# A change to a kernel

A Trainium2 kernel in Tile. Each change is traced through the code before it is run; then its result is given, and at the end why.

## The inputs

The reference program's inputs, by name, type and shape:

~~~text
x: float32 [4, 512, 256]
ctx_768: float32 [4, 64, 192]
L0_xattn_Wq: float32 [256, 256]
L0_xattn_bq: float32 [256]
L0_xattn_Wk: float32 [192, 256]
L0_xattn_bk: float32 [256]
L0_xattn_Wv: float32 [192, 256]
L0_xattn_bv: float32 [256]
L0_xattn_Wo: float32 [256, 256]
L0_xattn_bo: float32 [256]
L0_xattn_ln_g: float32 [256]
L0_xattn_ln_b: float32 [256]
L0_xattn_W1: float32 [256, 1024]
L0_xattn_b1: float32 [1024]
L0_xattn_W2: float32 [1024, 256]
L0_xattn_b2: float32 [256]
L1_xattn_Wq1: float32 [256, 1024]
L1_xattn_Wk1: float32 [256, 1024]
L1_xattn_Wv1: float32 [256, 1024]
L1_xattn_Wo1: float32 [1024, 256]
L1_xattn_bo1: float32 [256]
L1_xattn_Wq2: float32 [256, 1024]
L1_xattn_Wk2: float32 [192, 1024]
L1_xattn_Wv2: float32 [192, 1024]
L1_xattn_Wo2: float32 [1024, 256]
L1_xattn_bo2: float32 [256]
L1_xattn_Wp: float32 [256, 2048]
L1_xattn_bp: float32 [2048]
L1_xattn_Wf: float32 [1024, 256]
L1_xattn_bf: float32 [256]
L1_xattn_g1: float32 [256]
L1_xattn_b1: float32 [256]
L1_xattn_g2: float32 [256]
L1_xattn_b2: float32 [256]
L1_xattn_g3: float32 [256]
L1_xattn_b3: float32 [256]
L2_xattn_pre_w1: float32 [192, 256]
L2_xattn_pre_w2: float32 [256, 256]
L2_xattn_norm_w: float32 [4, 256]
L2_xattn_in_proj_w: float32 [4, 1024, 256]
L2_xattn_conv_w: float32 [4, 512, 4]
L2_xattn_conv_b: float32 [4, 512]
L2_xattn_x_proj_w: float32 [4, 48, 512]
L2_xattn_dt_proj_w: float32 [4, 512, 16]
L2_xattn_dt_proj_b: float32 [4, 512]
L2_xattn_A_log: float32 [4, 512, 16]
L2_xattn_D_param: float32 [4, 512]
L2_xattn_out_proj_w: float32 [4, 256, 512]
L2_xattn_final_norm_w: float32 [256]
L3_xattn_ln1_g: float32 [256]
L3_xattn_ln1_b: float32 [256]
L3_xattn_ln2_g: float32 [256]
L3_xattn_ln2_b: float32 [256]
L3_xattn_ln3_g: float32 [256]
L3_xattn_ln3_b: float32 [256]
L3_xattn_sa_wq: float32 [256, 256]
L3_xattn_sa_bq: float32 [256]
L3_xattn_sa_wk: float32 [256, 256]
L3_xattn_sa_bk: float32 [256]
L3_xattn_sa_wv: float32 [256, 256]
L3_xattn_sa_bv: float32 [256]
L3_xattn_sa_wo: float32 [256, 256]
L3_xattn_sa_bo: float32 [256]
L3_xattn_ca_wq: float32 [256, 256]
L3_xattn_ca_bq: float32 [256]
L3_xattn_ca_wk: float32 [256, 192]
L3_xattn_ca_bk: float32 [256]
L3_xattn_ca_wv: float32 [256, 192]
L3_xattn_ca_bv: float32 [256]
L3_xattn_ca_wo: float32 [256, 256]
L3_xattn_ca_bo: float32 [256]
L3_xattn_mlp_w1: float32 [1024, 256]
L3_xattn_mlp_b1: float32 [1024]
L3_xattn_mlp_w2: float32 [256, 1024]
L3_xattn_mlp_b2: float32 [256]
~~~

## The kernel

This version passes the check below. Parts that the changes do not touch are left out, as marked.

~~~python
from contextlib import ExitStack
import concourse.bass as bass
import concourse.tile as tile
from concourse import mybir
from concourse.masks import make_identity
from concourse._compat import with_exitstack
F32 = mybir.dt.float32
AF = mybir.ActivationFunctionType
ALU = mybir.AluOpType
AX = mybir.AxisListType
PSUM = bass.MemoryType.PSUM
DRAM = bass.MemoryType.DRAM
P = 128
B = 4
# ... lines 15 to 18 left out
DC = D // P
# ... lines 20 to 25 left out
EC = E // P
# ... lines 27 to 31 left out
_COLS = [
    ("l0_bq", 2), ("l0_bk", 2), ("l0_g", 2), ("l0_b", 2), ("l0_b1", 8),
    ("l1_g1", 2), ("l1_b1", 2), ("l1_g2", 2), ("l1_b2", 2), ("l1_g3", 2), ("l1_b3", 2), ("l1_bp", 16),
# ... lines 35 to 46 left out
_ROWS = ["l0_bv", "l0_bo", "l0_b2", "l1_bo1", "l1_bo2", "l1_bf", "l2_fw", "l3_bv", "l3_bo", "l3_cbv", "l3_cbo", "l3_mb2"]
_ROW = {name: i for i, name in enumerate(_ROWS)}
class Pieces:
    def __init__(self):
        self.queues = [[], [], []]
        self.front, self.prep, self.fill = self.queues
        self.norms, self.pend = [], []
        self.side, self.aside, self.busy = None, [], False
    def evict(self, norms=1):
        for ev, ps in self.pend:
            ev(ps)
        self.pend.clear()
        for _ in range(norms):
            if self.norms and next(self.norms[0], 0) == 0:
                self.norms.pop(0)
    def go_on(self, n):
        for _ in range(n):
            if self.side and next(self.side, 0) == 0:
                self.side = None
    def besides(self, psum, place, side):
        self.psum, self.place, self.side = psum, place, side
        return self
    def work_aside(self, n=1):
        for _ in range(min(n, len(self.aside))):
            mm, ev = self.aside.pop(0)
            tag, bufs = self.place
            self.pend.append((ev, mm(self.psum.tile([P, T], F32, name="ps_side", tag=tag, bufs=bufs))))
    def work(self, n=1, fill=1):
        for _ in range(n):
# ... lines 76 to 80 left out
            mm, ev, _ = q.pop(0)
            self.pend.append((ev, mm()))
    def until(self, ok):
        for _ in range(200):
            if ok():
                return
            self.evict()
# ... lines 88 to 90 left out
    def empty(self):
        return not (any(self.queues) or self.norms or self.pend or self.aside)
# ... lines 93 to 95 left out
def kernel_body(ctx: ExitStack, tc: tile.TileContext, t: dict, out: bass.AP):
    nc = tc.nc
    keep = ctx.enter_context(tc.tile_pool(name="keep", bufs=1))
# ... lines 99 to 109 left out
        at = _COL[name][0] + i
        return cols[:, at : at + n]
    def row(pool, name):
        r = pool.tile([P, D], F32, name=f"row_{name}")
        nc.scalar.dma_start(out=r, in_=t["rows"][_ROW[name]].partition_broadcast(P))
        return r
# ... lines 116 to 120 left out
    def affine(dst, src, mul=None, add=None):
# ... lines 122 to 131 left out
        else:
            nc.scalar.activation(
                dst, src, AF.Identity, scale=1.0 if mul is None else mul, bias=0.0 if add is None else add
# ... lines 135 to 155 left out
    def transposed(pool, psum, src, name, g=None, bb=None):
# ... lines 157 to 163 left out
    def ln_T(pool, psum, src, stats, b, g, bb):
# ... lines 165 to 171 left out
        return transposed(pool, psum, xn, "hT", g, bb)
# ... lines 173 to 176 left out
    def cross_kv(pool, psum, Wk, Wv, hd, bk=None, bv=None):
# ... lines 178 to 270 left out
    def prefix_pass(pool, tmp, dram, store, A, far, h63, tail, to):
        xi, zs, dt, dtx = (store[:, i * 4 * PT : (i + 1) * 4 * PT].rearrange("p (m t) -> p m t", m=EC) for i in range(4))
        def by_pe(*pairs):
            done = []
            def on(mm, ev):
# ... lines 276 to 278 left out
                def ev_on(ps):
                    ev(ps)
                    done.append(1)
                return mm_on, ev_on
            to().aside.extend(on(mm, ev) for mm, ev in pairs)
# ... lines 284 to 316 left out
        for l in range(L):
# ... lines 318 to 408 left out
            def sizes(m0):
# ... lines 410 to 418 left out
                def ev(ps):
                    for m in range(m0, m0 + 2):
                        nc.scalar.activation(
# ... lines 422 to 424 left out
                            bias=col("l2_dtb", l * EC + m),
# ... lines 426 to 444 left out
                hbs[i] = hb = tmp().tile([P, 2, PT], F32, name="phb", tag="phb", bufs=4)
# ... lines 446 to 465 left out
                    ys[m] = pool.tile([P, 2, PT], F32, name="py", tag="py", bufs=1)
# ... lines 467 to 479 left out
            if not more:
                to().side = None
# ... lines 482 to 500 left out
            if more:
                for _ in range(3):
# ... lines 503 to 517 left out
    def norm(pool, src, b, xns, bias=None, key=None, tag="xn", lag=1):
        mv = pool.tile([P, TPB, 2], F32, name="ln_mv", tag="ln_mv", bufs=3)
        rstd = pool.tile([P, TPB], F32, name="ln_rstd", tag="ln_rstd", bufs=3)
        for j in range(TPB):
            st = pool.tile([P, 6], F32, name="ln_st", tag="ln_st", bufs=4)
            nc.vector.bn_stats(out=st, in_=src[:, b * TPB + j, :])
            nc.vector.bn_aggr(out=mv[:, j, :], in_=st)
            yield
        nc.vector.tensor_scalar(rstd, mv[:, :, 1], EPS, None, ALU.add)
        nc.gpsimd.tensor_tensor(rstd, rstd, mhalf, ALU.pow)
        for _ in range(lag):
            yield
        xn = src if tag is None else pool.tile([P, TPB, D], F32, name=tag, tag=tag)
        for j in range(TPB):
            i = b * TPB + j
            nc.vector.tensor_scalar(
                xn[:, j, :], src[:, i, :], mv[:, j, 0:1], rstd[:, j : j + 1], ALU.subtract, ALU.mult
            )
            if bias is not None:
                add_bias(src, bias, i)
            if j == TPB - 1:
                xns[b if key is None else key] = xn
            yield
    def features(pool, psum, xns, hTs, b, c, ln, tag="hT"):
        def mm():
            if c == 0:
                hTs[b, 0] = pool.tile([P, DC, T], F32, name=tag, tag=tag)
            ps = psum.tile([P, T], F32, name="ps_tr", tag="pt", bufs=2)
            for j in range(TPB):
                nc.tensor.transpose(ps[:, j * P : (j + 1) * P], xns[b][:, j, c * P : (c + 1) * P], ident)
            return ps
        def ev(ps):
            if ln is None:
                nc.vector.tensor_copy(hTs[b, 0][:, c, :], ps)
            else:
                nc.vector.tensor_scalar(
                    hTs[b, 0][:, c, :], ps, col(ln[0], c), col(ln[1], c), ALU.mult, ALU.add
                )
            if c == DC - 1:
                hTs[b, 1] = True
        return mm, ev, lambda: b in xns
    def cross_stage(X, pool, psum, Kbd, Vbd, Wq, bq, Wo, W1, b1, W2, ln_q, ln_f, bias_q, bias_f, store=None, side=None, g_tiles=None):
        xns, hTs, xf, hF, qTs, pTs, ATs, outs, gTs = {}, {}, {}, {}, {}, {}, {}, {}, {}
        todo = Pieces()
        if side:
            side(todo.besides, psum, ("mi", 3))
        at = {"wo": 0, "ff": 0}
        def project(b, c):
            def mm():
                ps = psum.tile([P, T], F32, name="ps_q", tag="mi", bufs=3)
                matmul_k(ps, [(Wq[:, k, c * P : (c + 1) * P], hTs[b, 0][:, k, :]) for k in range(DC)])
# ... lines 569 to 574 left out
            return mm, ev, lambda: (b, 1) in hTs
        def queries(b):
            if ln_q is None:
                xns[b] = X[:, b * TPB : (b + 1) * TPB, :]
            todo.prep.extend(features(pool, psum, xns, hTs, b, c, ln_q) for c in range(DC))
            todo.prep.extend(project(b, c) for c in range(DC))
        def out(g, jj):
# ... lines 582 to 587 left out
            def ev(ps):
# ... lines 589 to 598 left out
                if j == TPB - 1:
                    if ln_q is None:
                        xb, n0 = outs[b], 0
                        todo.norms.append(norm(pool, xb, 0, xf, key=b, tag=None))
                    else:
                        todo.norms.append(norm(pool, X, b, xf, bias_f, tag="xf"))
                    todo.prep.extend(features(pool, psum, xf, hF, b, c, ln_f, "hF") for c in range(DC))
            return mm, ev, lambda: g in ATs
        def half(b):
            todo.until(lambda: (b, 1) in hF and at["ff"] == b)
            if g_tiles is None:
                g = pool.tile([P, FF // P, T], F32, name="gT", tag="gT")
                gTs[b] = [g[:, f, :] for f in range(FF // P)]
            else:
                gTs[b] = [g.rearrange("p c (f t) -> p (c f) t", t=T)[:, f, :] for g in g_tiles for f in range(4)]
            for f in range(FF // P):
                ps = psum.tile([P, T], F32, name="ps_f", tag="mi", bufs=3)
                matmul_k(ps, [(W1[:, c, f * P : (f + 1) * P], hF[b, 0][:, c, :]) for c in range(DC)])
                nc.scalar.activation(gTs[b][f], ps, AF.Gelu, bias=col(b1, f))
                if f % 2 == 0:
                    todo.evict(2)
                    todo.work_aside()
                    todo.go_on(1)
            todo.fill.extend(second(b, j) for j in range(TPB))
        def second(b, j):
            i = b * TPB + j
            def mm():
                ps = psum.tile([P, T], F32, name="ps_w2", tag="mi", bufs=3)
                matmul_k(ps[:, :D], [(gTs[b][f][:, j * P : (j + 1) * P], W2[:, f, :]) for f in range(FF // P)])
# ... lines 628 to 671 left out
        def through_values(g):
# ... lines 673 to 687 left out
            todo.front.extend(out(g, jj) for jj in range(2))
        with tc.manual_schedule():
            if ln_q is not None:
                for _ in norm(pool, X, 0, xns, bias_q):
                    pass
            queries(0)
            for i in range(NT + 3):
                b, j = divmod(i, TPB)
                if i < NT and j == 0:
                    if b >= 2:
                        half(b - 2)
                    if b < B - 1:
                        if ln_q is not None:
                            todo.norms.append(norm(pool, X, b + 1, xns, bias_q))
                        queries(b + 1)
                todo.evict(0)
# ... lines 704 to 710 left out
                todo.evict(3)
# ... lines 712 to 719 left out
            while todo.aside or todo.pend:
                todo.work_aside()
                todo.evict(0)
            assert todo.empty()
    def self_stage(X, pool, psum, wide, project, values, Wo, ln, bias, at_end=None, side=None):
# ... lines 725 to 731 left out
        qs, ks, Vs, xns, hTs, pTs, ATs = {}, {}, {}, {}, {}, {}, {}
        todo, pv = Pieces(), []
        if side:
            side(todo.besides, psum, ("pt", 2))
        front, prep, norms = todo.front, todo.prep, todo.norms
        evict, work, until = todo.evict, todo.work, todo.until
        at = {"chunk": -1, "pv": 0, "wo": 0}
        def projected(n, m, k):
            b, g = divmod(n, G)
            name, to = (("q", qs), ("k", ks))[k]
            def mm():
                ps = psum.tile([P, T], F32, name=f"ps_{name}", tag="mi", bufs=1)
                project(ps, k, 4 * g + m, hTs[b, 0])
# ... lines 745 to 749 left out
            return mm, ev, lambda: (b, 1) in hTs and at["chunk"] > 4 * n + m - 6
        def value(n, j):
            b, g = divmod(n, G)
            def mm():
                ps = psum.tile([P, T], F32, name="ps_v", tag="mi", bufs=1)
                values(ps, n, j, hTs[b, 0])
# ... lines 756 to 760 left out
            return mm, ev, lambda: (b, 1) in hTs and at["pv"] >= n - 1
# ... lines 762 to 774 left out
        def begin(n):
            b, g = divmod(n, G)
            if g == 0:
                prep.extend(features(pool, psum, xns, hTs, b, c, ln) for c in range(DC))
            prep.extend(projected(n, 0, k) for k in range(2))
            prep.extend(value(n, j) for j in range(TPB))
            prep.extend(projected(n, m, k) for m in range(1, 4) for k in range(2))
# ... lines 782 to 798 left out
        def softmaxed(k):
# ... lines 800 to 803 left out
            for h in range(2):
# ... lines 805 to 807 left out
                for x in range(2):
                    y = 2 * h + x
                    pr = prs[k, y] = pool.tile([P, T], F32, name="pr", tag="pr", bufs=6)
                    nc.scalar.activation(
                        pr, ps[:, x, :], AF.Exp, bias=nm[:, x : x + 1], accum_out=rs[:, y : y + 1]
# ... lines 813 to 830 left out
        def through_values(n_c):
            for _ in range(min(n_c, len(pv))):
# ... lines 833 to 852 left out
        def finish(c):
# ... lines 854 to 875 left out
            if m == 3:
                at["pv"] = n + 1
                front.extend(projected_out(n, j) for j in range(TPB))
        with tc.manual_schedule():
            for _ in norm(pool, X, 0, xns, bias):
                pass
# ... lines 882 to 884 left out
            for k in range(K + 4):
                n, r = divmod(k, SPG)
                if k < K and r == 0:
                    if n < NG - 1:
                        begin(n + 1)
                    elif at_end:
                        prep.append((lambda: None, lambda ps: at_end(), None))
                    if n % G == 0 and n // G < B - 1:
                        norms.append(norm(pool, X, n // G + 1, xns, bias, lag=6 if side else 1))
                evict()
# ... lines 895 to 904 left out
                if wide:
                    work()
                    evict(0)
                todo.go_on(1)
                through_values(lead // 2)
                evict(0)
# ... lines 911 to 914 left out
                evict()
# ... lines 916 to 920 left out
                evict(0)
                work()
                if back and (wide or (k - 1) % 2 == 1):
                    c, r1 = divmod(k - 1, spc)
                    hc = 2 * c + combos(k - 1)[0][0] // 2
                    pv.extend((hc, t4) for t4 in range(TPB))
            until(lambda: at["wo"] == NG)
            while todo.side or todo.aside or todo.pend:
                todo.work_aside()
                evict()
                todo.go_on(1)
            assert todo.empty() and not pv
    def project_T(psum, dst, W, hT, scale=None, bias=None, m0=0):
        for m in range(0, dst.shape[1], 2):
            ps = psum.tile([P, 2, T], F32, name="ps_q", tag="big")
            for k in range(2):
                at = (m0 + m + k) * P
                matmul_k(ps[:, k, :], [(W[:, c, at : at + P], hT[:, c, :]) for c in range(DC)])
            if bias is None:
                affine(dst[:, m : m + 2, :], ps, scale)
            else:
                for k in range(2):
                    b_col = col(bias, m0 + m + k)
                    if scale is None:
                        nc.vector.tensor_scalar(dst[:, m + k, :], ps[:, k, :], b_col, None, ALU.add)
                    else:
                        nc.vector.tensor_scalar(dst[:, m + k, :], ps[:, k, :], b_col, scale, ALU.add, ALU.mult)
    def add_bias(x_res, bias, i):
        nc.gpsimd.tensor_add(x_res[:, i, :], x_res[:, i, :], bias)
    def layer0(X, w8, side):
        with ExitStack() as st:
            wp = st.enter_context(tc.tile_pool(name="w0", bufs=1))
            pool = st.enter_context(tc.tile_pool(name="a0", bufs=1))
            Wkv = pool.tile([P, 2, 2, D], F32, name="Wkv", tag="hF")
            for k, name in enumerate(("L0_Wk", "L0_Wv")):
                nc.sync.dma_start(out=Wkv[:CP, k], in_=t[name].rearrange("(c p) n -> p c n", p=CP))
            Wk, Wv = Wkv[:CP, 0], Wkv[:CP, 1]
            Wq = load_w(wp, "L0_Wq", [P, DC, D])
            for b in range(B):
                nc.sync.dma_start(
                    out=X[:, b * TPB : (b + 1) * TPB, :],
                    in_=t["x"][b].rearrange("(j p) d -> p j d", p=P),
                )
            Wo = load_w(wp, "L0_Wo", [P, DC, D])
            W1 = load_w(w8, "L0_W1", [P, DC, FF], tag="w8")
            W2 = load_w(w8, "L0_W2", [P, FF // P, D], tag="w8")
            g_tiles = [w8.tile([P, DC, FF], F32, name="g0", tag="w8") for _ in range(2)]
            bv, bo, b2 = (row(wp, n) for n in ("l0_bv", "l0_bo", "l0_b2"))
            with tc.tile_pool(name="ps0k", bufs=2, space=PSUM) as psum:
                Kbd, Vbd = cross_kv(pool, psum, Wk, Wv, 16, "l0_bk", bv)
            with tc.tile_pool(name="ps0", bufs=1, space=PSUM) as psum:
                cross_stage(
                    X, pool, psum, Kbd, Vbd, Wq, "l0_bq", Wo, W1, "l0_b1", W2,
                    None, ("l0_g", "l0_b"), bo, b2, side=side, g_tiles=g_tiles,
                )
    def layer1(X, wp, w, ws, side, res):
        with ExitStack() as st:
            pool = st.enter_context(tc.tile_pool(name="a1s", bufs=1))
            psum = st.enter_context(tc.tile_pool(name="ps1s", bufs=1, space=PSUM))
            bo1 = row(pool, "l1_bo1")
            def project(ps, k, m, hT, to=None):
                if hT is not None:
                    W = w[("Wq1", "Wk1")[k]]
                    matmul_k(ps, [(W[:, c, m * P : (m + 1) * P], hT[:, c, :]) for c in range(DC)])
                else:
                    nc.scalar.activation(to, ps, AF.Identity, scale=1.0 if k else 0.125)
            def values(ps, n, j, hT, V=None):
                g = n % 2
                if hT is not None:
                    matmul_k(
                        ps, [(hT[:, c, j * P : (j + 1) * P], w["Wv1"][:, c, g * T : (g + 1) * T]) for c in range(DC)]
                    )
                    return None
                if j == 0:
                    V = pool.tile([P, TPB, T], F32, name="V", tag="V", bufs=2)
                affine(V[:, j, :], ps)
                return V
            def at_end():
                for n in ("Wk2", "Wv2"):
                    w[n] = load_l1(wp, n)
            self_stage(X, pool, psum, True, project, values, w["Wo1"], ("l1_g1", "l1_b1"), bo1, at_end=at_end, side=side)
        side.close()
        with ExitStack() as st:
            wp2 = ws.enter_context(tc.tile_pool(name="w8b", bufs=3))
            for n in ("Wq2", "Wo2", "Wf"):
# ... lines 1006 to 1011 stand in the diff
            Kbd, Vbd = cross_kv(pool, psum, w["Wk2"], w["Wv2"], 64)
            stats = ln_stats(pool, X, 0)
            for b in range(B):
                hT = ln_T(pool, psum, X, stats, b, "l1_g2", "l1_b2")
                if b < B - 1:
                    stats = ln_stats(pool, X, b + 1)
                for i in range(b * TPB, (b + 1) * TPB):
                    add_bias(X, bo2, i)
                qT = pool.tile([P, 8, T], F32, name="qT", tag="qT")
                project_T(psum, qT, w["Wq2"], hT, 0.125)
                for j in range(0, TPB, 2):
# ... lines 1023 to 1034 stand in the diff
            def mm():
                ps = psum.tile([P, T], F32, name="ps_w2", tag="o", bufs=2)
                matmul_k(
                    ps[:, :D], [(gTs[b][:, f, j * P : (j + 1) * P], w["Wf"][:, f, :]) for f in range(FF // P)]
                )
                return ps
            def ev(ps):
                nc.vector.tensor_add(X[:, i, :], ps[:, :D], X[:, i, :])
            return mm, ev, None
        def result(b, c):
            def mm():
                ps = psum.tile([P, T], F32, name="ps_tr", tag="pt", bufs=2)
                for j in range(TPB):
                    nc.tensor.transpose(ps[:, j * P : (j + 1) * P], X[:, b * TPB + j, c * P : (c + 1) * P], ident)
                return ps
            def ev(ps):
                if c:
                    nc.vector.tensor_copy(hT[:, c, b, :], ps)
                else:
# ... lines 1054 to 1066 stand in the diff
                gT = gTs[b] = pool.tile([P, FF // P, T], F32, name="gT", tag="gT", bufs=2)
                for f in range(FF // P):
                    ps = psum.tile([P, 2, T], F32, name="ps_f", tag="big", bufs=2)
                    for k, n in ((1, "Wpg"), (0, "Wpa")):
                        matmul_k(
                            ps[:, k, :],
                            [(w[n][:, c, f * P : (f + 1) * P], hTs[b, 0][:, c, :]) for c in range(DC)],
                        )
                    ge = pool.tile([P, T], F32, name="ge", tag="ge", bufs=2)
# ... lines 1076 to 1084 stand in the diff
                if b >= B - 2:
                    for b1 in range(B - 1) if b == B - 2 else (b,):
                        todo.fill.extend(result(b1, c) for c in range(DC))
            while not todo.empty():
                todo.work(1)
                todo.evict()
    def load_l1(wp, n):
        if n in ("Wk2", "Wv2"):
            return load_w(wp, f"L1_{n}", [CP, 2, FF], CP, tag="w8")
        if n in ("Wo1", "Wo2", "Wf"):
            return load_w(wp, f"L1_{n}", [P, FF // P, D], tag="w8")
        if n in ("Wpa", "Wpg"):
            half = 0 if n == "Wpa" else FF
            return load_w(wp, f"L1_{n}", [P, DC, FF], src=t["L1_Wp"][:, half : half + FF], tag="w8")
        return load_w(wp, f"L1_{n}", [P, DC, FF], tag="w8")
    def softplus(dst, src, bias):
        nc.scalar.activation(dst, src, AF.Softplus, bias=bias)
    def layer2(hT, A, far, h63, tail, X, fw, wl, late):
        with ExitStack() as st:
            pool = st.enter_context(tc.tile_pool(name="a2", bufs=1))
            dram = st.enter_context(tc.tile_pool(name="scr", bufs=3, space=DRAM))
            psum = st.enter_context(tc.tile_pool(name="ps2", bufs=1, space=PSUM))
            NU = L * B
            PS = 2 * (NS // 2)
            US = 2 * PS
            FS = 10
            banks = [0, 1]
            held = {}
            def bank(name="m"):
                k = banks.pop(0)
                tl = psum.tile([P, T], F32, name=f"ps_{name}", tag=f"m{k}", bufs=1)
                held[id(tl)] = k, tl
                return tl
            wants = []
            def need(n, rank):
                me = (rank, n)
                while len(banks) < n + sum(k for r, k in wants if r < rank):
                    if me not in wants:
                        wants.append(me)
                    yield
                if me in wants:
                    wants.remove(me)
            def done(*tiles):
                banks.extend(held.pop(id(tl))[0] for tl in tiles)
            def load_layer(l):
                w = {
                    "x": load_w(wl, "inx", [P, DC, E], src=t["L2_in"][l][:, :E], tag="inx"),
                    "xp": load_w(wl, "xp", [P, EC, NX], src=t["L2_xp"][l], tag="xp", bufs=2),
                }
                w["dg"] = wl.tile([P, EC, 4, P], F32, name="w_dg", tag="dg")
                w["dD"] = wl.tile([P, EC, P], F32, name="w_dD", tag="dD", bufs=2)
                return w
            def load_late(l, w):
                w["z"] = load_w(wl, "inz", [P, DC, E], src=t["L2_in"][l][:, E:], tag="inz")
            units = [{} for _ in range(NU)]
            weights = {}
            def front(n):
                l, b = divmod(n, B)
                q = units[n]
                if b == 0:
                    weights[l] = load_layer(l)
                w = q["w"] = weights[l]
                h = hT[:, :, b, :]
                while n > 1 and not units[n - 2].get("hn_read"):
                    yield
                hn = q["hn"] = pool.tile([P, DC, T], F32, name="hn", tag="hn", bufs=2)
                nc.scalar.activation(hn, h, AF.Square)
                yield
                yield
                yield from need(1, 3)
                ps = bank("r")
                for i in range(TPB):
                    matmul_k(ps[:, i : i + 1], [(hn[:, c, i * P : (i + 1) * P], mean_w) for c in range(DC)])
                yield
                yield
                rstd = pool.tile([P, TPB], F32, name="rstd", tag="rstd")
                nc.vector.tensor_scalar(rstd, ps[:, :TPB], EPS, None, ALU.add)
                done(ps)
                if b == 0:
                    for m in range(EC):
# ... lines 1165 to 1198 left out
                def biased(m, cv):
                    nc.scalar.activation(xi[:, m, :], cv, AF.Identity, bias=col("l2_cb", l * EC + m))
# ... lines 1201 to 1219 left out
                to_silu.append(xi)
# ... lines 1221 to 1241 left out
                for _ in range(6 if n > 1 else 3):
# ... lines 1243 to 1247 left out
                for _ in range(3):
                    yield
                q["fronted"] = True
            def step(n, pair):
# ... lines 1252 to 1258 left out
                for i, m in enumerate(ms):
# ... lines 1260 to 1263 left out
                    nc.scalar.activation(dt2[:, i, :], ps, AF.Identity, bias=col("l2_dtb", l * EC + m))
# ... lines 1265 to 1272 left out
                for i, m in enumerate(ms):
# ... lines 1274 to 1288 left out
                    got.append((dt, dtx, h0))
                    yield
            def gate(n):
# ... lines 1292 to 1306 left out
                to_silu.append(zs)
            def gated(n, pair):
# ... lines 1309 to 1326 left out
                for c in range(DC):
# ... lines 1328 to 1333 left out
                    h = hT[:, c, b, :]
# ... lines 1335 to 1337 left out
            def tokens(b):
# ... lines 1339 to 1341 left out
                for j in range(0, TPB, 2):
                    yield from need(1, 1)
                    ps = bank("tk")
                    for k in range(2):
                        for c in range(DC):
                            nc.tensor.transpose(
                                ps[:, (2 * k + c) * P : (2 * k + c + 1) * P],
                                hT[:, c, b, (j + k) * P : (j + k + 1) * P],
# ... lines 1350 to 1362 left out
                for _ in range(4 if b < B - 1 else 1):
# ... lines 1364 to 1375 left out
            def maps(i, k):
                n, pair, s2, _ = where(i)
# ... lines 1378 to 1467 left out
            last = NU * US + 32
            active = []
            ready = [False]
            with tc.manual_schedule():
                for i in range(first, last):
# ... lines 1473 to 1475 left out
                    if 0 <= n < NU and r == 0:
                        starts.append(step(n, 1))
                    if 0 <= n < NU and r == LAG + 1:
                        starts.append(gate(n))
                    if r == PS and 0 <= n + 1 < NU:
                        starts.append(step(n + 1, 0))
                    if i in (first, first + 8) or 0 <= n < NU - 2 and r == FS:
                        active.append(front(0 if i == first else 1 if i < 0 else n + 2))
                    if (NU - B + 1) * US <= i < NU * US and r == 20:
                        active.append(tokens(n - 1 - (NU - B)))
                    if i == NU * US + 2:
                        active.append(tokens(B - 1))
# ... lines 1488 to 1534 left out
    def layer3(X, wa):
        with ExitStack() as st:
            wp = st.enter_context(tc.tile_pool(name="w3", bufs=1))
# ... lines 1538 to 1543 left out
            bv, bo, cbv, cbo, mb2 = (row(wp, n) for n in ("l3_bv", "l3_bo", "l3_cbv", "l3_cbo", "l3_mb2"))
            with tc.tile_pool(name="a3s", bufs=1) as pool, tc.tile_pool(name="ps3s", bufs=1, space=PSUM) as psum:
# ... lines 1546 to 1548 left out
                def project(ps, k, m, hT, to=None):
                    if hT is not None:
                        matmul_k(ps, [(wa["qk"[k]][:, c, m * P : (m + 1) * P], hT[:, c, :]) for c in range(DC)])
# ... lines 1552 to 1555 left out
                def values(ps, n, j, hT, V=None):
                    if hT is not None:
                        matmul_k(ps[:, :D], [(hT[:, c, j * P : (j + 1) * P], wa["v"][:, c, :]) for c in range(DC)])
# ... lines 1559 to 1567 left out
            with tc.tile_pool(name="a3c", bufs=1) as pool:
                with tc.tile_pool(name="ps3k", bufs=2, space=PSUM) as psum:
# ... lines 1570 to 1572 left out
                with tc.tile_pool(name="ps3c", bufs=1, space=PSUM) as psum:
# ... lines 1574 to 1577 left out
    hT_pool = ctx.enter_context(tc.tile_pool(name="hT_pool", bufs=1))
    hT = hT_pool.tile([P, DC, B, T], F32, name="hT_res")
# ... lines 1580 to 1587 left out
    class Beside:
        def __init__(self, stack):
            self.stack = stack
            self.pool = stack.enter_context(tc.tile_pool(name="pre", bufs=1))
            self.tmp = self.pool
            self.now = None
            store = hT.rearrange("p c b t -> p (c b t)")
# ... lines 1595 to 1601 left out
        def last(self, pool, n):
            self.tmp = pool
            for _ in range(n):
                if next(self.steps, 0) == 0:
                    return
    with ExitStack() as st:
        predram = st.enter_context(tc.tile_pool(name="prescr", bufs=2, space=DRAM))
        wp = st.enter_context(tc.tile_pool(name="w8", bufs=4))
        xp = st.enter_context(tc.tile_pool(name="X1", bufs=1))
        X = xp.tile([P, NT, D], F32, name="X")
        side = Beside(st.enter_context(ExitStack()))
        layer0(X, wp, side)
        w = {n: load_l1(wp, n) for n in ("Wq1", "Wk1", "Wv1", "Wo1")}
        layer1(X, wp, w, st, side, hT)
    with ExitStack() as st:
        xp = st.enter_context(tc.tile_pool(name="X3", bufs=1))
        X = xp.tile([P, NT, D], F32, name="X")
        fw = row(xp, "l2_fw")
        wl = st.enter_context(tc.tile_pool(name="w2", bufs=1))
# ... lines 1621 to 1628 left out
        layer2(hT, A, far[:, 0:1], h63, tail, X, fw, wl, late)
        layer3(X, wa)
def _layout(a):
# ... lines 1632 to 1639 left out
    c = {
# ... lines 1641 to 1643 left out
        "l1_g3": vec(l1["g3"]), "l1_b3": vec(l1["b3"]), "l1_bp": vec(l1["bp"]),
# ... lines 1645 to 1654 left out
    r = {
        "l0_bv": l0["bv"], "l0_bo": l0["bo"], "l0_b2": l0["b2"], "l1_bo1": l1["bo1"], "l1_bo2": l1["bo2"],
        "l1_bf": l1["bf"], "l2_fw": l2["final_norm_w"], "l3_bv": l3["sa_bv"], "l3_bo": l3["sa_bo"],
# ... lines 1658 to 1660 left out
    o = {
        "x": a["x"],
        "cols": np.concatenate([c[n] for n, _ in _COLS], axis=1),
# ... lines 1664 to 1690 left out
~~~

## The check

Each version is built for the chip and then run in the instruction-level simulator with its race detector on. The run must end, and the outputs must be finite and agree with the reference within bounds. A version can fail by a data race, a semaphore race, a deadlock, NaN or inf, wrong values, a read of memory that it has not written, or a refusal by the build. The simulator fills memory that was never written with NaN and refuses most reads of bytes that still belong to an earlier tile. Tile gives a tile its slot at its first write; tiles of one tag take their slots in the order in which the code first writes them, while other ready work may be reordered; a deadlock over slots is found when the kernel is built.

## Change 1, to the kernel above

~~~diff
--- before.py
+++ after.py
@@ -1006,6 +1006,8 @@
                 w[n] = load_l1(wp2, n)
             for n in ("Wpa", "Wpg"):
                 w[n] = load_l1(wp, n)
+            pn = ws.enter_context(tc.tile_pool(name="a1n", bufs=1))
+            bf, xns = row(pn, "l1_bf"), {}
             pool = st.enter_context(tc.tile_pool(name="a1c", bufs=1))
             psum = st.enter_context(tc.tile_pool(name="ps1c", bufs=2, space=PSUM))
             bo2 = row(pool, "l1_bo2")
@@ -1023,12 +1025,15 @@
                     cross_group(
                         pool, psum, qT, j, b, Kbd, Vbd, 64, w["Wo2"], lambda i: X[:, i, :], lambda i: X[:, i, :]
                     )
+                if b == B - 2:
+                    for _ in norm(pn, X, 0, xns, bf):
+                        pass
         with ExitStack() as st:
             pool = st.enter_context(tc.tile_pool(name="a1f", bufs=1))
             psum = st.enter_context(tc.tile_pool(name="ps1f", bufs=1, space=PSUM))
-            gated_stage(X, pool, psum, w, row(pool, "l1_bf"), side, res)
-    def gated_stage(X, pool, psum, w, bias, side, hT):
-        xns, hTs, gTs = {}, {}, {}
+            gated_stage(X, pool, pn, psum, w, xns, bf, side, res)
+    def gated_stage(X, pool, pn, psum, w, xns, bias, side, hT):
+        hTs, gTs = {}, {}
         todo = Pieces()
         def second(b, j):
             i = b * TPB + j
@@ -1054,13 +1059,11 @@
                     nc.scalar.copy(hT[:, c, b, :], ps)
             return mm, ev, None
         with tc.manual_schedule():
-            for _ in norm(pool, X, 0, xns, bias):
-                pass
             todo.prep.extend(features(pool, psum, xns, hTs, 0, c, ("l1_g3", "l1_b3")) for c in range(DC))
             for b in range(B):
                 todo.until(lambda: (b, 1) in hTs)
                 if b < B - 1:
-                    todo.norms.append(norm(pool, X, b + 1, xns, bias))
+                    todo.norms.append(norm(pn, X, b + 1, xns, bias))
                     todo.prep.extend(
                         features(pool, psum, xns, hTs, b + 1, c, ("l1_g3", "l1_b3")) for c in range(DC)
                     )
@@ -1076,9 +1079,9 @@
                     nc.scalar.activation(ge, ps[:, 1, :], AF.Gelu, bias=col("l1_bp", 8 + f))
                     todo.work(1)
                     nc.vector.scalar_tensor_tensor(gT[:, f, :], ps[:, 0, :], col("l1_bp", f), ge, ALU.add, ALU.mult)
-                    todo.evict(2)
-                    if f % 2 and b < B - 1:
-                        side.last(pool, 3)
+                    todo.evict(3)
+                    if f in (1, 3, 5) and b < B - 1:
+                        side.last(pool, 4)
                 if b == B - 2:
                     side.last(pool, 40)
                 todo.fill.extend(second(b, j) for j in range(TPB))
~~~

### Trace

1. The diff, hunk by hunk.
- Hunk 1: new SBUF pool `a1n` (`pn`, bufs=1) entered on `ws`, after `w8b` and before `a1c` and `ps1c`. `bf` (tile `row_l1_bf`, [P, D]) and the dict `xns` are created here.
- Hunk 2: at `b == B - 2` (b = 2) of the cross loop, `norm(pn, X, 0, xns, bf)` runs whole. Tags `ln_mv`, `ln_rstd`, `ln_st` and `xn` now sit in `pn`. It reads and writes X tiles 0..TPB-1. `gated_stage` receives `pn`, `xns` and `bf`.
- Hunk 3: the block-0 `norm` leaves `gated_stage`. The norms of blocks 1..3 use `pn`.
- Hunk 4: `todo.evict(2)` becomes `evict(3)`. `side.last(pool, 3)` at f = 1, 3, 5, 7 becomes `side.last(pool, 4)` at f = 1, 3, 5.

2. Sizes from printed lines. `("l0_g", 2)` gives DC = 2, so D = 256. `("l0_b1", 8)` gives FF // P = 8. In `tokens`, `ps[:, (2 * k + c) * P ...]` reaches 4·128 columns of a [P, T] fp32 tile. One bank holds 512 fp32, so T = 512 and TPB = 4.

3. Does `pn` break the order in which pools are opened and closed? `ws` is the outer `st` passed as `layer1(X, wp, w, st, side, hT)`. It holds `prescr`, `w8`, `X1`, the stack of `side`, then `w8b`, then `a1n`. `a1c` and `ps1c` open after `a1n` on the inner `st` and close first. `a1f` and `ps1f` open later and also close before `ws`. The nesting stays last in, first out. `side.close()` is called before `w8b` opens, and its body is left out.

4. Space. `pn` per partition: `xn` 4·256·4 = 4096 B, `row_l1_bf` 1024 B, `ln_mv` 3 × 32 B, `ln_rstd` 3 × 16 B, `ln_st` 4 × 24 B, each before padding. That is about 5.5 KiB.
- During `gated_stage` these same tags leave `a1f`, so that phase is about neutral.
- During the cross phase `pn` is extra, beside `w8` (4 × 8192), `w8b` (3 × 8192), X (16·256·4 = 16384), `hT_res` (2·4·512·4 = 16384) and `a1c`.
- The tiles of `cross_kv`, `cross_group` and `keep` are left out, so the total cannot be formed.

5. Is X block 0 final when the moved norm reads it? In the cross loop, trip b = 0 does `ln_T` on block 0, `ln_stats(pool, X, 1)`, `add_bias(X, bo2, i)` for i = 0..3, and `cross_group` with `lambda i: X[:, i, :]`. Trip 1 works on tiles 4..7 and trip 2 on tiles 8..11. The norm follows trip 2. Trip 3 works on tiles 12..15. No printed line of trip 3 names tiles 0..3. The body of `cross_group` is left out; it gets `j, b` and plain lambdas, with no queue to defer into. Block 0 therefore holds the same values as at the old position.

6. Inside the moved norm. `bn_stats` reads `src[:, 0..3, :]`. For each j, `tensor_scalar(xn[:, j, :], src[:, i, :], ...)` reads X before `add_bias(src, bias, i)` writes it on GpSimd. Both operands of that add are SBUF, which GpSimd may touch. Read and write fall on the same tile X and are traced in that order, so Tile orders the VectorE read before the GpSimd write. The bias `l1_bf` is added to block 0 once, because the old call is removed in hunk 3. `bf` is written by `nc.scalar.dma_start(out=r, ...)` in hunk 1, before its first read.

7. Neighbours on each engine. On VectorE the added `bn_stats`, `bn_aggr` and `tensor_scalar` fall between trip 2's tail and trip 3's `ln_T`. They share no tile with those except X, at other indices. On GpSimd, `tensor_tensor(rstd, rstd, mhalf, ALU.pow)` and four adds precede trip 3's `add_bias(X, bo2, 12..15)`. The Trainium skill, GPSIMD Engine Reference, warns that consecutive Pool instructions are no barrier between cores. Each of these instructions is elementwise, each core stays on its own 16 partitions, and none reads what its neighbour wrote. The removed block held no explicit wait.

8. The single `xn` slot in `pn`: can it deadlock? xn0 is written in the cross phase. It is read by `features(..., 0, c)` for c = 0, 1, with ready test `b in xns`, which is already true for b = 0. `todo.until(lambda: (b, 1) in hTs)` passes only after both transposes and both evictions are traced. Only then is `norm(pn, X, 1, ...)` appended, so xn1's first write comes after every reader of xn0. The same holds for trips b = 1 and b = 2. `ln_mv` and `ln_rstd` have 3 slots for 4 norms run one after another, and the fourth takes the slot of the finished first.

9. `evict(3)` run by hand. A norm yields 4 + 1 + 4 = 9 times, and a tenth `next` pops it. At three per f: f = 0 does stats j = 0..2. f = 1 does stats j = 3, the lag and xn j = 0. f = 2 does xn j = 1..3 and sets `xns[b + 1]`. Before the change this took until f = 4. So `features(b + 1)` can issue from f = 3.

10. Does the earlier `features(b + 1)` starve the `hT` tag? `hTs[b, 0]` takes the bufs=1 of `a1f`. Its first write is in `ev`, on VectorE, while the matmuls of f = 4..7 still read `hTs[b, 0]`. If that write waits for the slot ahead of `scalar_tensor_tensor`, `ps_f` (2 slots) is never freed, and a cycle forms. The question is whether the change moves the write across that line.
- Before: `xns` is set at f = 4. With `fill` holding four `second(b - 1, j)`, the transposes can issue at f = 5 and be evicted there, with f = 6, 7 still to read.
- For b = 0 both `front` and `fill` are empty, so before the change `work(1)` at f = 5 had only `features(1, 0)` to pick.
- The selection in `work`, lines 76 to 80, is left out, as are the lines creating `a1f`'s handling of the tag beyond those printed. The passing version already had a ready `features` item with later readers pending. The change shifts it from f = 5 to f = 3, with the same kind of pending readers. Step 10 shows no new cycle, but it cannot be closed fully from printed lines.

11. `fill` against `prep`. `second(b - 1, j)` reads `gTs[b - 1]` (bufs=2) and adds into X block b-1. The norm of block b+1 touches other tiles. `result` items for blocks 0..2 are queued behind `second(2, j)` in one FIFO, as before. `ps_tr` (tag `pt`, 2 slots) is evicted in the same f in which it is written.

12. Side steps. Old count per block: 4 × 3 = 12. New count: 3 × 4 = 12. The total of 36 over b = 0..2, plus `side.last(pool, 40)`, is unchanged. `Beside` keeps its store in `hT`, and `result` writes `hT[:, c, b, :]` only after that last call, so this order stands. The steps' yields are left out. They now fall up to two f earlier, in the same sequence.

13. Weighing. Values are unchanged by steps 5, 6 and 12, and pool nesting holds by step 3. The open risks are the 5.5 KiB added to the cross phase (a refusal by the build) and the `hT` slot in step 10 (a deadlock), and neither is shown by printed lines. The riskiest new access is the read of xn0 across the pool boundary. It is closed by `pn = ws.enter_context(...)`, which keeps the tile alive through `gated_stage`. The forecast is a pass.

Verdict before the run: it passes the check (chance of passing: 66 in 100).

### Result

The version deadlocked.

~~~text
DeadlockException: Deadlock detected!
Tile hT_8960 (needed by I-8967, InstTensorScalarPtr from kernel.py::553) is waiting for a slot of tag 'hT' (without tag= or offset=, a tile's tag is its name) of pool 'a1f' (bufs=1); all of that tag's slots are held by hT_8860.
Tile pm0_8997 (needed by I-8998, InstDMACopy from kernel.py::442) is waiting for a slot of tag 'pm0' (without tag= or offset=, a tile's tag is its name) of pool 'a1f' (bufs=2); all of that tag's slots are held by pm0_8979, pm0_8988.
Tile phb_8986 (needed by I-8987, InstTensorTensor from kernel.py::446) is waiting for a slot of tag 'phb' (without tag= or offset=, a tile's tag is its name) of pool 'a1f' (bufs=4); all of that tag's slots are held by phb_8922, phb_8930, phb_8968, phb_8977.
Tile ps_f_9062 (needed by I-9063, InstMatmult from kernel.py::145) is waiting for a slot of tag 'big' of pool 'ps1f' (bufs=2); all of that tag's slots are held by ps_f_9004, ps_f_9018.
If the tiles on a line above must be live at the same time, raise bufs= for their tag or give some of them another tag.
  line 1690, in kernel: with tile.TileContext(nc) as tc:
~~~

## Trying a fix

Step 10 names this cycle: `hT_8960` waits behind `hT_8860`, and `ps_f_9062`, the matmul of f = 6, waits behind `ps_f_9004` and `ps_f_9018`. Two `big` slots cover only two later f, so `xns[b + 1]` must not be set before f = 4; a longer lag does that without space.

~~~diff
--- before.py
+++ after.py
@@ -1064,5 +1064,5 @@
                 todo.until(lambda: (b, 1) in hTs)
                 if b < B - 1:
-                    todo.norms.append(norm(pn, X, b + 1, xns, bias))
+                    todo.norms.append(norm(pn, X, b + 1, xns, bias, lag=6))
                     todo.prep.extend(
                         features(pool, psum, xns, hTs, b + 1, c, ("l1_g3", "l1_b3")) for c in range(DC)
~~~

With `lag=6` the fourth `xn` write is call 14 of the norm. At three calls per f it falls at f = 4, so the first `hT` write comes after the `scalar_tensor_tensor` of f = 5, and f = 6 and 7 find both `big` slots freed. No space is added. The waits on `pm0` and `phb` likely follow from the stalled VectorE queue; if the four side steps per call cause them on their own, a second deadlock shows. Chance of passing: 86 in 100.

The patched version passed the check.

The run confirms that `lag=6` removes the deadlock, with no second one behind the `pm0` or `phb` waits; the patched version was not run on a chip. The patch cures the fault. It gives up the earlier `xn` writes and `features`, while the early statistics and the rest stay. "must not be set before f = 4" holds only for one slot; a second `hT` slot would also end this wait, if its 4096 B per partition fit. That `ps_f_9062` is f = 6 rests on the left-out selection in `work`.

## Why change 1 failed

The rule comes from the check's description and the message: a tile takes its slot at its first write, and waits while all of its tag's slots are held; the holder keeps its slot until its last access ends, here the last reader of `hT_8860`. The blocked `hT` write also holds back every later VectorE instruction in the manual order, so only the trips of f that find a `big` slot without them can still run.

With `evict(2)` the write could come no earlier than f = 5, and the remaining f = 6 and 7 fitted the two slots.

On a chip. The build stops while the instructions are being ordered, so no program exists and nothing reaches a chip.

The trace in hindsight. Step 10 named the cycle and then let it go: "The change shifts it from f = 5 to f = 3, with the same kind of pending readers." It assumed that the kind of reader mattered. It listed the pending trips but never counted them against the slots. With two `big` slots, two more trips of f can run after the VectorE write blocks. A write at f = 5 leaves two, which fit; a write at f = 3 leaves four, which do not. Step 9 already held both positions, and step 10 had noted that for b = 0 `work(1)` at f = 5 had only `features(1, 0)` to pick.

Step 10 also spoke of further lines on `a1f`'s handling of the tag as left out, though the printed `bufs=1` and `tag=tag` already settle it. Step 4's sum is 5360 B before padding, about 5.2 KiB. Step 13 said that printed lines show neither risk; for the `hT` slot that was false, since `evict(3)`, the one slot and the two `big` slots are all printed and only the selection in `work` is not. The space risk of step 13 was no fault: the patched version keeps `pn` and builds.

To carry over. Where the order on each engine is fixed and a change of pacing moves the first write of a tile earlier while its tag's slots are all held, count the trips that still read the old holder against the slots those trips can take without the blocked engine. If the trips outnumber the slots, forecast a deadlock.
